# Gated edge messages, segment sums into nodes, and normalised node update

A Trainium2 kernel in raw Bass, and a series of changes to it. Each change is traced through the code, then its result is given.

A node phase prepares rows in `x_sb`, which the sync queue stores to `gather_table`, and fills `aggT`. The edge loop then runs over units of four 128-edge tiles. The sync queue loads attributes into the `raw` ring, the tensor engine runs two layers through `LA` and `LB`, the scalar engine applies Relu, GpSimd gathers source rows into `hx`, and the vector engine gates the second layer's output and adds the gathered rows. One-hot matmuls sum the messages of seven units into an `SG` bank, and finished node tiles are updated between units. Semaphores counted per unit or per tile order the engines, and `s_o1`, with `s_oa` for `hx`, guards the buffers allocated in the space that `x_sb` gives up.

## The inputs

The reference program's inputs, by name, type and shape:

~~~text
x: float32 [6250, 256]
src: int32 [206250]
dst: int32 [206250]
edge_attr_65: float32 [206250, 65]
L0_gnn_W_e1: float32 [256, 64]
L0_gnn_b_e1: float32 [256]
L0_gnn_W_e2: float32 [256, 256]
L0_gnn_b_e2: float32 [256]
L0_gnn_W_le: float32 [256, 256]
L0_gnn_b_le: float32 [256]
L0_gnn_W_g1: float32 [256, 256]
L0_gnn_b_g1: float32 [256]
L0_gnn_ln_g: float32 [256]
L0_gnn_ln_b: float32 [256]
L0_gnn_W_g2: float32 [256, 256]
L0_gnn_b_g2: float32 [256]
~~~

## The kernel

This version passes the check below. Parts that the changes do not touch are left out, as marked.

~~~python
import concourse.bass as bass
from concourse import mybir
from contextlib import ExitStack
F32 = mybir.dt.float32
F32R = mybir.dt.float32r
I32 = mybir.dt.int32
ALU = mybir.AluOpType
ACT = mybir.ActivationFunctionType
AX = mybir.AxisListType
N = 6250
E = 206250
D = 256
F = 64
EPS = 1e-05
P = 128
NT = 49
NP = NT * P
LAST = N - (NT - 1) * P
ST = 125
NS = E // ST
TILES = (E + P - 1) // P
FULL = E // P
TAIL = E - FULL * P
UNITS = TILES // 4
GU = 7
GROUPS = (UNITS + GU - 1) // GU
GE = GU * 4 * P
TOP = NP - P
NR = 8
NX = 4
NW = 1
LEAD = 3
FUSE = 7
SPLIT = 9
EDGES = 1
LATE = 8
FIRST = 8
ASIDE = 4
COUNT = 12
OWN = 9
HOLD = 2
NXT = 3
TILE_AFTER = {g: 6 * ((g - 3) // GU) + (g - 3) % GU for g in range(3, GROUPS) if (g - 3) % GU < GU - 1}
NEED = 8
NODE_GROUPS = [(4 * g, min(4, NT - 4 * g)) for g in range((NT + 3) // 4)]
def gnn(nc, x, src, dst, src_m, dst_m, pol_m, pol, first, attrT, attr_m, W_e1T, b_e1, b_e1r, W_e2, b_e2, W_leT, b_le,
        W_g1T, b_g1, ln_g, ln_b, W_g2T, b_g2, out):
    ctx = ExitStack()
    with ctx:
        tables = nc.dram_tensor("gather_table", [NP, D], F32, kind="Internal").ap()
        aggd = nc.dram_tensor("aggregate_table", [NP + P, D], F32, kind="Internal").ap()
        def sb(name, shape, dt=F32, c=ctx):
            return c.enter_context(nc.sbuf_tensor(name, shape, dt))
        def sem(name, c=ctx):
            return c.enter_context(nc.semaphore(name))
        bank = [ctx.enter_context(nc.psum_tensor(f"bank{i}", [P, 512], F32)) for i in range(8)]
        ident = sb("ident", [P, P])
        ones = sb("ones", [P, P])
        iota = sb("iota", [P, P])
        aggT = sb("aggT", [P, 2, NP])
        w1 = sb("w1", [P, D])
        c2r = sb("c2r", [P, D], F32R)
        g1r = sb("g1r", [P, D], F32R)
        g2r = sb("g2r", [P, D], F32R)
        onr = sb("onr", [P, P], F32R)
        eps = sb("eps", [P, 1])
        sidx = sb("sidx", [P, TILES], I32)
        slot = sb("slot", [P, TILES])
        gt = sb("gt", [P, TILES])
        base = sb("base", [P, GROUPS])
        base_i = sb("base_i", [1, GROUPS], I32)
        flag_i = sb("flag_i", [1, 1], I32)
        b1 = sb("b1", [P, 2])
        wc = sb("wc", [P, 2, D])
        c2 = sb("c2", [P, D])
        ble = sb("ble", [P, D])
        lng = sb("lng", [P, 2])
        lnb = sb("lnb", [P, 2])
        wg1 = sb("wg1", [P, 2, D])
        wg2 = sb("wg2", [P, 2, D])
        st = sb("st", [P, NT, 6])
        mv = sb("mv", [P, NT, 2])
        rs = sb("rs", [P, NT])
        def setup(c):
            we2 = sb("we2", [P, 2, D], F32, c)
            wle = sb("wle", [P, 2, D], F32, c)
            bg1 = sb("bg1", [1, D], F32, c)
            bg2 = sb("bg2", [1, D], F32, c)
            be2 = sb("be2", [P, 2], F32, c)
            iota_i = sb("iota_i", [P, P], I32, c)
            dst_i = sb("dst_i", [P, TILES], I32, c)
            first_i = sb("first_i", [P, GROUPS], I32, c)
            need_i = sb("need_i", [P, NEED, GU], I32, c)
            need = sb("need", [P, GROUPS], F32, c)
            low2 = sb("low2", [P, 5], F32, c)
            bad = sb("bad", [P, 1], F32, c)
            s_w = sem("s_w", c)
            s_i = sem("s_i", c)
            s_m = sem("s_m", c)
            s_io = sem("s_io", c)
            s_z = sem("s_zp", c)
            s_c = sem("s_c", c)
            s_v = sem("s_v", c)
            s_bad = sem("s_bad", c)
            s_f = sem("s_f", c)
            loads = [
                (w1[0:F, :], W_e1T), (w1[F:P, :], W_e1T),
                (b1[:, :], b_e1),
                (we2[:, :, :], W_e2.rearrange("(k p) n -> p k n", p=P)),
                (be2[:, :], b_e2),
                (wle[:, :, :], W_leT.rearrange("(k p) n -> p k n", p=P)),
                (bg1[:, :], b_g1[None, :]),
                (lng[:, :], ln_g),
                (lnb[:, :], ln_b),
                (bg2[:, :], b_g2[None, :]),
            ]
            edges = [
                (dst_i[:, 0:FULL], dst_m), (dst_i[0:TAIL, FULL:TILES], dst[FULL * P:E][:, None]),
                (sidx[:, 0:FULL], src_m), (sidx[0:TAIL, FULL:TILES], src[FULL * P:E][:, None]),
                (gt[:, 0:FULL], pol_m), (gt[0:TAIL, FULL:TILES], pol[FULL * P:E][:, None]),
                (first_i[:, :], first[None, :].broadcast_to([P, GROUPS])),
            ]
            def weights(eng):
                for dst_ap, src_ap in loads:
                    eng.dma_start(dst_ap, src_ap).then_inc(s_w, 16)
            def indices(eng):
                eng.wait_ge(s_z, 3)
                for dst_ap, src_ap in edges:
                    eng.dma_start(dst_ap, src_ap).then_inc(s_i, 16)
            def gpsimd(eng):
                eng.memset(dst_i[:, FULL:TILES], 2 * NP).then_inc(s_z, 1)
                eng.memset(sidx[:, FULL:TILES], 0).then_inc(s_z, 1)
                eng.memset(gt[:, FULL:TILES], 0.0).then_inc(s_z, 1)
                eng.memset(ones[:, :], 1.0).then_inc(s_m, 1)
                eng.memset(onr[:, :].bitcast(F32), 1.0).then_inc(s_m, 1)
                eng.memset(c2r[:, :].bitcast(F32), 0.0).then_inc(s_m, 1)
                eng.memset(g1r[:, :].bitcast(F32), 0.0).then_inc(s_m, 1)
                eng.memset(g2r[:, :].bitcast(F32), 0.0).then_inc(s_m, 1)
                eng.iota(iota_i[:, :], pattern=[[1, P]], base=0, channel_multiplier=0).then_inc(s_io, 1)
# ... lines 140 to 143 left out
            def fuse(eng):
                eng.wait_ge(s_w, 16 * len(loads))
                for k in range(2):
                    for m in range(2):
                        eng.matmul(bank[0][:, D * k:D * k + D], we2[:, m, P * k:P * k + P], wle[:, m, :],
                                   start=(m == 0), stop=(m == 1))
                for m in range(2):
                    last = eng.matmul(bank[1][:, 0:D], be2[:, m:m + 1].broadcast_to([P, P]), wle[:, m, :],
                                      start=(m == 0), stop=(m == 1))
                last.then_inc(s_c, 1)
            def count_bad(eng):
                eng.wait_ge(s_bad, 1)
                eng.wait_ge(s_m, 5)
                eng.matmul(bank[6][0:1, D:D + 1], bad[:, 0:1], ones[:, 0:1], start=True, stop=True).then_inc(s_f, 1)
            n = [0]
            def link(eng, ins):
                n[0] += 1
                ins.then_inc(s_v, 1)
                eng.wait_ge(s_v, n[0])
            def vector(eng):
# ... lines 164 to 168 left out
                eng.wait_ge(s_c, 1)
                eng.tensor_copy(wc[:, :, :], bank[0][:, :].rearrange("p (k n) -> p k n", k=2))
                link(eng, eng.tensor_copy(c2[:, :], bank[1][:, 0:D]))
                yield
# ... lines 173 to 221 left out
            def flag(eng):
                eng.wait_ge(s_f, 1)
                eng.tensor_copy(flag_i[:, :], bank[6][0:1, D:D + 1]).then_inc(s_fl, 1)
# ... lines 225 to 228 left out
        def nodes(c, tag, s_o1, s_o, again, cx):
# ... lines 230 to 232 left out
            G = len(NODE_GROUPS)
# ... lines 234 to 245 left out
            def loads(eng):
                for g, (t, n) in enumerate(NODE_GROUPS[:-1]):
                    eng.dma_start(x_sb[:, t:t + n, :],
                                  x[t * P:(t + n) * P, :].rearrange("(t p) d -> p t d", p=P)).then_inc(s_x[g], 16)
                    if g == 0:
                        eng.dma_start(ble[:, :], b_le[None, :].broadcast_to([P, D])).then_inc(s_bl, 16)
                eng.wait_ge(s_z, 1)
                eng.dma_start(x_sb[0:LAST, NT - 1, :], x[(NT - 1) * P:N, :]).then_inc(s_x[-1], 16)
            def stores(eng):
                for g, (t, n) in enumerate(NODE_GROUPS):
                    eng.wait_ge(s_hb, g + 1)
                    eng.dma_start(tables[t * P:(t + n) * P, :].rearrange("(t p) d -> p t d", p=P),
                                  x_sb[:, t:t + n, :]).then_inc(s_o1 if g < FIRST else s_o, 16)
                    yield g
            def vector(eng):
                eng.memset(x_sb[96:P, NT - 1, :], 0.0).then_inc(s_z, 1)
                def finish_group(g):
                    t, n = NODE_GROUPS[g]
                    eng.wait_ge(s_sq, g + 1)
                    eng.reciprocal(rs[:, t:t + n], rs[:, t:t + n]).then_inc(s_rs, 1)
                    eng.wait_ge(s_rs, g + 1)
                    eng.scalar_tensor_tensor(out=nb[:, t:t + n], in0=mv[:, t:t + n, 0], scalar=-1.0,
                                             in1=rs[:, t:t + n], op0=ALU.mult, op1=ALU.mult).then_inc(s_n, 1)
# ... lines 269 to 284 left out
            def scalar(eng):
                def evacuate(g):
                    t, n = NODE_GROUPS[g]
                    eng.wait_ge(s_t, g + 1)
                    for k in range(2):
                        last = eng.copy(aggT[:, k, t * P:(t + n) * P], bank[4 + 2 * (g % 2) + k][:, 0:n * P])
                    last.then_inc(s_e, 1)
                eng.wait_ge(s_id, 3)
                def root(g):
                    t, n = NODE_GROUPS[g]
                    eng.wait_ge(s_ag, g + 1)
                    eng.activation(rs[:, t:t + n], mv[:, t:t + n, 1], ACT.Sqrt, bias=eps[:, 0:1]).then_inc(s_sq, 1)
                root(0)
                for g, (t, n) in enumerate(NODE_GROUPS):
# ... lines 299 to 304 left out
                    for j in range(n):
                        last = eng.activation(h[:, g % 2, j, :], x_sb[:, t + j, :], ACT.Relu,
                                              bias=nb[:, t + j:t + j + 1], scale=rs[:, t + j:t + j + 1])
                    last.then_inc(s_h, 1)
                    if g == 0:
# ... lines 310 to 342 left out
        s_oa = sem("s_oa")
        s_o1 = sem("s_o1")
        s_wg = sem("s_wg")
        s_wt = sem("s_wt")
        s_sl = sem("s_sl")
        s_gb = sem("s_gb")
        s_fl = sem("s_fl")
        r_load = [sem(f"r_load{i}") for i in range(NR)]
        r_l1 = sem("r_l1")
        n_o = sem("n_o")
        early = ExitStack()
        raw = sb("raw", [P, NR, 256], F32, early)
        def loaded(eng, u):
            eng.wait_ge(r_load[u % NR], 16 * (u // NR + 1))
        def load_raw(eng, u):
            eng.dma_start(raw[:, u % NR, :], attr_m[u, :, :]).then_inc(r_load[u % NR], 16)
        def nodes_again():
            with ExitStack() as c:
# ... lines 361 to 364 left out
                def _(eng):
                    eng.wait_ge(n_o, 16 * NT)
                    b["loads"](eng)
                    for _ in b["stores"](eng):
                        pass
                    eng.wait_ge(s_ob, 16 * len(NODE_GROUPS))
                @block.scalar
                def _(eng):
                    for _ in b["scalar"](eng):
                        pass
                @block.gpsimd
                def _(eng):
                    for _ in b["gpsimd"](eng):
                        pass
                @block.tensor
                def _(eng):
                    for _ in b["tensor"](eng):
                        pass
                @block.vector
                def _(eng):
                    eng.wait_ge(n_o, 16 * NT)
                    for _ in b["vector"](eng):
                        pass
        def edge_path():
            with ExitStack() as c:
                a = setup(c)
                mhl = sb("mhl", [P, 2, 4, 2, D], F32R, c)
                mh = mhl[:, :, :, 0, :]
                ml = mhl[:, :, :, 1, :]
                with ExitStack() as cx:
                    b = nodes(c, "a", s_o1, s_oa, 0, cx)
                hh = sb("hh", [P, 2, 2, 2, D], F32, c)
                oh = sb("oh", [P, 3, 4, P], F32R, c)
                xt = sb("xt", [P, NXT, D], F32, c)
                sb("apart", [P, D], F32, c)
                agw = sb("agw", [P, 2, D], F32, c)
                hn = sb("hn", [P, 2, D], F32, c)
                rt = sb("rt", [P, 2, 2, P], F32, c)
                hx = sb("hx", [P, NX, 4, D], F32, c)
                r_hx = [sem(f"r_hx{i}", c) for i in range(4 * NX)]
                r_hh = sem("r_hh", c)
                r_l2 = sem("r_l2", c)
                r_sd = sem("r_sd", c)
                r_t = sem("r_t", c)
                r_mh = sem("r_mh", c)
                r_ml = sem("r_ml", c)
                r_oh = sem("r_oh", c)
                r_sg = sem("r_sg", c)
                r_ev = sem("r_ev", c)
                n_x = [sem(f"n_x{i}", c) for i in range(NXT)]
                n_up = sem("n_up", c)
                n_st = sem("n_st", c)
                n_ag = sem("n_ag", c)
                n_sq = sem("n_sq", c)
                n_rs = sem("n_rs", c)
                n_hn = sem("n_hn", c)
                n_tu = sem("n_tu", c)
                n_rt = sem("n_rt", c)
                n_dn = sem("n_dn", c)
                n_y = sem("n_y", c)
                r_tr = sem("r_tr", c)
                r_ad = sem("r_ad", c)
                LA = [bank[0], bank[1]]
                LB = [bank[2], bank[3], bank[4], bank[5]]
                SG = [bank[6], bank[7]]
                def after(t):
                    return min(GU * (t // 6) + t % 6 + 3, GROUPS - 1)
                def home(t):
                    return LA[0] if t == NT - 1 else SG[after(t) % 2]
                def rows(t):
                    return LAST if t == NT - 1 else P
                def seeds(u):
                    return 2 * (u - 2)
                block = c.enter_context(nc.Block())
                @block.sync
                def _(eng):
                    def x_load(t):
                        if t >= NXT:
                            eng.wait_ge(n_o, 16 * (t - NXT + 1))
                        eng.dma_start(xt[0:rows(t), t % NXT, :], x[t * P:t * P + rows(t), :]).then_inc(n_x[t % NXT], 16)
                    def store(t):
                        eng.wait_ge(n_y, t + 1)
                        eng.dma_start(out[t * P:t * P + rows(t), :], xt[0:rows(t), t % NXT, :]).then_inc(n_o, 16)
# ... lines 448 to 451 left out
                    for g in b["stores"](eng):
                        if g == EDGES:
                            a["indices"](eng)
                        if g == LATE:
                            load_raw(eng, 2)
                            load_raw(eng, 3)
                    for u in range(4, NR):
                        load_raw(eng, u)
                    eng.dma_start(wg1[:, :, :], W_g1T.rearrange("(k p) n -> p k n", p=P)).then_inc(s_wg, 16)
                    eng.dma_start(wg2[:, :, :], W_g2T.rearrange("(k p) n -> p k n", p=P)).then_inc(s_wg, 16)
                    eng.wait_ge(s_o1, 16 * FIRST)
                    for t in range(NXT):
                        x_load(t)
                    place = {GU * g + 27: t for g, t in TILE_AFTER.items()}
                    done = 0
                    for n in range(NR, UNITS):
                        eng.wait_ge(r_l1, 2 * (n - NR) + 2)
                        load_raw(eng, n)
                        if n in place:
                            done = place[n] + 1
                            if done >= 2:
                                x_load(done + 1)
                            store(done - 1)
                    for t in range(done, NT):
                        if t >= 1 and t + 2 < NT:
                            x_load(t + 2)
                        store(t)
                @block.gpsimd
                def _(eng):
                    a["gpsimd"](eng)
                    for _ in b["gpsimd"](eng):
                        pass
                    eng.wait_ge(a["s_i"], a["n_i"])
                    eng.wait_ge(s_o1, 16 * FIRST)
                    eng.wait_ge(s_oa, 16 * (len(NODE_GROUPS) - FIRST))
                    for u in range(UNITS):
                        if u >= NX and u % NW == 0:
                            eng.wait_ge(r_t, 2 * (u + NW - 1 - NX) + 2)
                        if u >= LEAD:
                            eng.wait_ge(r_l2, 2 * (u - LEAD) + 2)
                        for j in range(4):
                            t = 4 * u + j
                            eng.indirect_dma_start(out=hx[:, u % NX, j, :], out_offset=None, in_=tables,
                                                   in_offset=bass.IndirectOffsetOnAxis(ap=sidx[:, t:t + 1], axis=0)
                                                   ).then_inc(r_hx[t % (4 * NX)], 16)
                @block.scalar
                def _(eng):
                    def hidden_high(u):
                        if u >= 2:
                            eng.wait_ge(r_l2, 2 * (u - 2) + 2)
                        for q in range(2):
                            eng.wait_ge(r_l1, 2 * u + q + 1)
                            for k in range(2):
                                last = eng.activation(hh[:, u % 2, q, k, :], LA[q][:, D * k:D * k + D], ACT.Relu,
                                                      bias=b1[:, k:k + 1])
                            last.then_inc(r_hh, 1)
                    def seed(u):
                        eng.wait_ge(r_ml, 2 * (u - 2) + 2)
                        for q in range(2):
                            eng.copy(LB[(2 * u + q) % 4][:, :].rearrange("p (j n) -> p j n", j=2),
                                     c2[:, :].rearrange("p (a n) -> p a n", a=1).broadcast_to([P, 2, D])).then_inc(r_sd, 1)
                    def message_high(u, q):
                        if u >= 2:
                            eng.wait_ge(r_sg, u - 1)
                        eng.wait_ge(r_t, 2 * u + q + 1)
                        eng.activation(mh[:, u % 2, 2 * q:2 * q + 2, :],
                                       LB[(2 * u + q) % 4][:, :].rearrange("p (j n) -> p j n", j=2),
                                       ACT.Relu).then_inc(r_mh, 1)
                    def window_out(g):
                        eng.wait_ge(r_sg, min(GU * g + GU, UNITS))
                        if g >= 2:
                            eng.wait_ge(r_tr, g - 1)
                        eng.copy(agw[:, g % 2, :], SG[g % 2][:, 0:D]).then_inc(r_ev, 1)
                    def root(t):
                        eng.wait_ge(n_ag, t + 1)
                        eng.activation(rs[:, t:t + 1], mv[:, t:t + 1, 1], ACT.Sqrt, bias=eps[:, 0:1]).then_inc(n_sq, 1)
                    def lift(t):
                        eng.wait_ge(n_tu, t + 1)
                        if t == 0:
                            eng.wait_ge(a["s_w"], a["n_w"])
                        if t >= 2:
                            eng.wait_ge(n_dn, t - 1)
                        for k in range(2):
                            last = eng.activation(rt[:, t % 2, k, :], home(t)[:, D + k * P:D + k * P + P], ACT.Relu,
                                                  bias=lnb[:, k:k + 1], scale=lng[:, k:k + 1])
                        last.then_inc(n_rt, 1)
                    eng.wait_ge(b["s_id"], 1)
# ... lines 539 to 541 left out
                    eng.wait_ge(a["s_w"], a["n_w"])
                    eng.wait_ge(s_o1, 16 * FIRST)
                    hidden_high(0)
                    eng.wait_ge(s_wt, 1)
# ... lines 546 to 567 left out
                def _(eng):
                    def onehot(u):
                        if u >= 3:
                            eng.wait_ge(r_sg, u - 2)
                        eng.tensor_tensor(oh[:, u % 3, :, :],
                                          iota[:, :].rearrange("p (a n) -> p a n", a=1).broadcast_to([P, 4, P]),
                                          slot[:, 4 * u:4 * u + 4].rearrange("p (j n) -> p j n", n=1).broadcast_to([P, 4, P]),
                                          ALU.is_equal).then_inc(r_oh, 1)
                    def total(u, q):
                        eng.wait_ge(r_l2, 2 * u + q + 1)
                        for j in range(2):
                            t = 4 * u + 2 * q + j
                            eng.wait_ge(r_hx[t % (4 * NX)], 16 * (t // (4 * NX) + 1))
                            b = LB[(2 * u + q) % 4][:, D * j:D * j + D]
                            last = eng.scalar_tensor_tensor(out=b, in0=b, scalar=gt[:, t:t + 1],
                                                            in1=hx[:, u % NX, 2 * q + j, :],
                                                            op0=ALU.mult, op1=ALU.add)
                        last.then_inc(r_t, 1)
# ... lines 586 to 605 left out
                    def stats(t):
                        eng.wait_ge(n_up, t + 1)
                        eng.bn_stats(st[:, t, :], home(t)[:, 0:D]).then_inc(n_st, 1)
                    def moments(t):
                        eng.wait_ge(n_st, t + 1)
                        eng.bn_aggr(mv[:, t, :], st[:, t, :]).then_inc(n_ag, 1)
                    def invert(t):
                        eng.wait_ge(n_sq, t + 1)
                        eng.reciprocal(rs[:, t:t + 1], rs[:, t:t + 1]).then_inc(n_rs, 1)
                    def norm(t):
                        eng.wait_ge(n_rs, t + 1)
                        if t >= 2:
                            eng.wait_ge(n_tu, t - 1)
                        eng.tensor_scalar(hn[:, t % 2, :], home(t)[:, 0:D], mv[:, t, 0:1], rs[:, t:t + 1],
                                          ALU.subtract, ALU.mult).then_inc(n_hn, 1)
                    def finish(t):
                        eng.wait_ge(n_dn, t + 1)
                        eng.wait_ge(n_x[t % NXT], 16 * (t // NXT + 1))
                        r = rows(t)
                        eng.tensor_tensor(xt[0:r, t % NXT, :], home(t)[0:r, 0:D], xt[0:r, t % NXT, :],
                                          ALU.add).then_inc(n_y, 1)
                    own = a["vector"](eng)
                    for step in b["vector"](eng):
                        if OWN <= step < OWN + 3:
                            next(own)
                    for _ in own:
                        pass
                    own = a["edges"](eng)
                    next(own)
                    next(own)
                    aside = a["aside"](eng)
                    for _ in own:
                        pass
                    eng.wait_ge(s_sl, 1)
                    eng.wait_ge(s_o1, 16 * FIRST)
                    onehot(0)
                    for u in range(UNITS):
                        t = TILE_AFTER.get(u // GU - 1)
                        if u % GU == 4 and t is not None:
                            stats(t)
                        if u % GU == 5 and t is not None:
                            norm(t)
                        total(u, 0)
                        if u % GU == 4 and t is not None:
                            moments(t)
                        total(u, 1)
                        if u % GU == 0 and u // GU - 2 in TILE_AFTER:
                            finish(TILE_AFTER[u // GU - 2])
                        message_low(u)
                        if u + 1 < UNITS:
                            onehot(u + 1)
                        if u % GU == 4 and t is not None:
                            invert(t)
                        if u % GU == 2 and u >= GU:
                            window_add(u // GU - 1)
                        if u >= ASIDE:
                            next(aside, None)
                        if u == COUNT + 1:
                            a["flag"](eng)
                    stats(NT - 3)
                    moments(NT - 3)
                    window_add(GROUPS - 1)
                    invert(NT - 3)
                    norm(NT - 3)
                    for t in (NT - 2, NT - 1):
                        stats(t)
                        moments(t)
                    for t in (NT - 2, NT - 1):
                        invert(t)
                        norm(t)
                    finish(NT - 3)
                    finish(NT - 2)
                    finish(NT - 1)
                @block.tensor
                def _(eng):
                    c2w = c2r[:, :].rearrange("p (a n) -> p a n", a=1).broadcast_to([P, 2, D])
                    def first_layer(u):
                        if u == 0:
                            eng.wait_ge(s_wt, 1)
                        loaded(eng, u)
                        if u >= 1:
                            eng.wait_ge(r_hh, 2 * (u - 1) + 2)
                        for k in range(2):
                            for h in range(2):
                                last = eng.matmul(LA[h][:, D * k:D * k + D], w1[F * h:F * h + F, k * P:k * P + P],
                                                  raw[F * h:F * h + F, u % NR, :], start=True, stop=True)
                                if k == 1:
                                    last.then_inc(r_l1, 1)
                    def second_layer(u):
                        eng.wait_ge(r_hh, 2 * u + 2)
                        if u == 1:
                            eng.wait_ge(b["s_e"], len(NODE_GROUPS))
                        for q in range(2):
                            seeded = u >= 2
                            if seeded:
                                eng.wait_ge(r_sd, seeds(u) + q + 1)
                            else:
                                eng.matmul(LB[(2 * u + q) % 4][:, :], onr[:, :], c2w, start=True, stop=False)
                            for j in range(2):
                                o = LB[(2 * u + q) % 4][:, D * j:D * j + D]
                                for k in range(2):
                                    last = eng.matmul(o, hh[:, u % 2, q, k, j * P:j * P + P], wc[:, k, :],
                                                      start=False, stop=(j == 1 and k == 1), skip_group_check=seeded)
                            last.then_inc(r_l2, 1)
                    def segment(u):
                        g = u // GU
                        eng.wait_ge(r_ml, 2 * u + 2)
                        if u % GU == 0 and g - 2 in TILE_AFTER:
                            eng.wait_ge(n_y, TILE_AFTER[g - 2] + 1)
                        elif u % GU == 0 and g >= 2:
                            eng.wait_ge(r_ad, g - 1)
                        if u == 2 * GU:
                            eng.wait_ge(s_fl, 1)
                        ends = u % GU == GU - 1 or u == UNITS - 1
                        for j in range(4):
                            for i in range(2):
                                last = eng.matmul(SG[g % 2][:, 0:D], oh[:, u % 3, j, :], mhl[:, u % 2, j, i, :],
                                                  start=(u % GU == 0 and j == 0 and i == 0), stop=(ends and j == 3 and i == 1))
                        last.then_inc(r_sg, 1)
                    def window_turn(g):
                        eng.wait_ge(r_ev, g + 1)
                        for k in range(2):
                            last = eng.transpose(SG[g % 2][:, D + k * P:D + k * P + P], agw[:, g % 2, k * P:k * P + P], ident[:, :])
                        last.then_inc(r_tr, 1)
                    def up(t, k):
                        if k == 0:
                            if t == 0:
                                eng.wait_ge(s_wg, 32)
                                eng.wait_ge(s_gb, 1)
                            eng.wait_ge(r_ad, after(t) + 1)
                            eng.matmul(home(t)[:, 0:D], onr[:, :], g1r[:, :], start=True, stop=False)
                        last = eng.matmul(home(t)[:, 0:D], aggT[:, k, t * P:t * P + P], wg1[:, k, :], start=False, stop=(k == 1))
                        if k == 1:
                            last.then_inc(n_up, 1)
                    def turn(t):
                        eng.wait_ge(n_hn, t + 1)
                        for k in range(2):
                            last = eng.transpose(home(t)[:, D + k * P:D + k * P + P], hn[:, t % 2, k * P:k * P + P], ident[:, :])
                        last.then_inc(n_tu, 1)
                    def down(t, k):
                        if k == 0:
                            eng.wait_ge(n_rt, t + 1)
                            eng.matmul(home(t)[:, 0:D], onr[:, :], g2r[:, :], start=True, stop=False)
                        last = eng.matmul(home(t)[:, 0:D], rt[:, t % 2, k, :], wg2[:, k, :], start=False, stop=(k == 1))
                        if k == 1:
                            last.then_inc(n_dn, 1)
# ... lines 752 to 789 left out
        def general_path(tag):
            with ExitStack() as c:
                zz = sb(f"zz{tag}", [P, 2, D], F32, c)
                raw = sb(f"raw{tag}", [F, ST], F32, c)
                pl = sb(f"pol{tag}", [ST, 1], F32, c)
                gate = sb(f"gate{tag}", [ST, 1], F32, c)
# ... lines 796 to 821 left out
                    def _(eng):
                        eng.memset(zz[:, :, :], 0.0).then_inc(s0, 1)
                        eng.wait_ge(s2, 1)
                        eng.tensor_copy(tr[:, :], tr_i[:, :])
                    @block.gpsimd
                    def _(eng):
                        eng.memset(low[:, :], 1.0).then_inc(s1, 1)
                        eng.iota(tr_i[:, :], pattern=[[0, 1]], base=NP, channel_multiplier=1).then_inc(s2, 1)
                        eng.wait_ge(s1, 1)
                        eng.affine_select(out=low[:, :], in_=low[:, :], compare_op=ALU.is_gt, fill=0.0,
                                          base=0, pattern=[[-1, P]], channel_multiplier=1)
                    @block.sync
                    def _(eng):
                        eng.wait_ge(s0, 1)
                        for t in range(0, NT + 1, 2):
                            eng.dma_start(aggd[t * P:(t + 2) * P, :].rearrange("(t p) d -> p t d", p=P),
                                          zz[:, :, :]).then_inc(s3, 16)
                        eng.wait_ge(s3, 16 * len(range(0, NT + 1, 2)))
# ... lines 840 to 850 left out
                with nc.Fori(0, NS) as i:
                    with nc.Block() as block:
                        @block.sync
                        def _(eng):
                            for s in every:
                                eng.sem_clear(s)
                        @block.gpsimd
                        def _(eng):
                            eng.dma_reset(range(sg.num, sg.num + 1))
                            eng.dma_reset(range(s_sc.num, s_sc.num + 1))
                            eng.sem_clear(sg)
                            eng.sem_clear(s_sc)
                    with nc.Block() as block:
                        @block.sync
                        def _(eng):
                            e0 = i * ST
                            eng.dma_start(raw[:, :], attrT[1:1 + F, bass.ds(e0, ST)]).then_inc(sl, 16)
                            eng.dma_start(pl[:, :], pol[bass.ds(e0, ST)][:, None]).then_inc(sl, 16)
                            eng.dma_start(si[:, :], src[bass.ds(e0, ST)][:, None]).then_inc(sl, 16)
                            eng.dma_start(di[:, :], dst[bass.ds(e0, ST)][:, None]).then_inc(sl, 16)
                            eng.dma_start(dbi[:, :], dst[bass.ds(e0, ST)][None, :].broadcast_to([ST, ST])).then_inc(sl, 16)
                        @block.gpsimd
                        def _(eng):
                            eng.wait_ge(sl, 80)
                            eng.indirect_dma_start(out=hx[:, :], out_offset=None, in_=tables,
                                                   in_offset=bass.IndirectOffsetOnAxis(ap=si[:, 0:1], axis=0)).then_inc(sg, 16)
                            eng.wait_ge(s_ss, 1)
                            eng.indirect_dma_start(out=aggd,
                                                   out_offset=bass.IndirectOffsetOnAxis(ap=ti[:, 0:1], axis=0),
                                                   in_=ssum[:, :], in_offset=None, compute_op=ALU.add).then_inc(s_sc, 16)
                            eng.wait_ge(s_sc, 16)
                        @block.tensor
                        def _(eng):
                            eng.wait_ge(sl, 80)
                            for k in range(2):
                                last = eng.matmul(bank[k][:, 0:ST], w1[0:F, k * P:k * P + P], raw[:, :], start=True, stop=True)
                            last.then_inc(s_l1, 1)
                            eng.wait_ge(s_hid, 1)
                            for k in range(2):
                                eng.matmul(bank[2][0:ST, 0:D], hid[:, k, :], wc[:, k, :], start=(k == 0), stop=False)
                            eng.matmul(bank[2][0:ST, 0:D], ones[0:1, 0:ST], c2[0:1, :], start=False, stop=True).then_inc(s_l2, 1)
                            eng.wait_ge(s_ms, 1)
                            eng.matmul(bank[3][0:ST, 0:D], eq[:, :], msr[:, :], start=True, stop=True).then_inc(s_sum, 1)
                        @block.scalar
                        def _(eng):
                            eng.wait_ge(s_l1, 1)
                            for k in range(2):
                                last = eng.activation(hid[:, k, :], bank[k][:, 0:ST], ACT.Relu, bias=b1[:, k:k + 1])
                            last.then_inc(s_hid, 1)
                        @block.vector
                        def _(eng):
                            n = [0]
                            def link(ins):
                                n[0] += 1
                                ins.then_inc(s_v, 1)
                                eng.wait_ge(s_v, n[0])
# ... lines 907 to 931 left out
                    def _(eng):
                        for t in range(NT):
                            if t >= 2:
                                eng.wait_ge(s_at, t - 1)
                            eng.dma_start(ag[:, t % 2, :], aggd[t * P:(t + 1) * P, :]).then_inc(s_al[t % 2], 16)
                    @block.tensor
                    def _(eng):
                        for t in range(NT):
                            eng.wait_ge(s_al[t % 2], 16 * (t // 2 + 1))
                            if t >= 2:
                                eng.wait_ge(s_ad, t - 1)
                            for k in range(2):
                                last = eng.transpose(bank[t % 2][:, k * P:k * P + P], ag[:, t % 2, k * P:k * P + P], ident[:, :])
                            last.then_inc(s_at, 1)
                    @block.vector
                    def _(eng):
                        for t in range(NT):
                            eng.wait_ge(s_at, t + 1)
                            to = aggT[:, :, t * P:(t + 1) * P]
                            eng.tensor_tensor(to, bank[t % 2][:, 0:2 * P].rearrange("p (k n) -> p k n", k=2), to,
                                              ALU.add).then_inc(s_ad, 1)
        def node_update():
            with ExitStack() as c:
# ... lines 955 to 969 left out
                def rows(t):
                    return LAST if t == NT - 1 else P
                @block.sync
                def _(eng):
                    for t in range(NT):
                        r = rows(t)
                        if t >= 1:
                            eng.wait_ge(u_o, 16 * t)
                        eng.dma_start(xt[0:r, :], x[t * P:t * P + r, :]).then_inc(u_x, 16)
                        eng.wait_ge(u_y, t + 1)
                        eng.dma_start(out[t * P:t * P + r, :], xt[0:r, :]).then_inc(u_o, 16)
                    eng.wait_ge(u_o, 16 * NT)
                @block.tensor
                def _(eng):
                    for t in range(NT):
                        if t >= 1:
                            eng.wait_ge(u_hn, t)
                        eng.matmul(bank[0][:, 0:D], onr[:, :], g1r[:, :], start=True, stop=False)
                        eng.matmul(bank[0][:, 0:D], aggT[:, 0, t * P:t * P + P], wg1[:, 0, :], start=False, stop=False)
                        eng.matmul(bank[0][:, 0:D], aggT[:, 1, t * P:t * P + P], wg1[:, 1, :], start=False,
                                   stop=True).then_inc(u_up, 1)
                        eng.wait_ge(u_hn, t + 1)
                        if t >= 1:
# ... lines 993 to 997 left out
                        if t >= 1:
                            eng.wait_ge(u_y, t)
                        eng.matmul(bank[2][:, 0:D], onr[:, :], g2r[:, :], start=True, stop=False)
                        eng.matmul(bank[2][:, 0:D], rt[:, 0, :], wg2[:, 0, :], start=False, stop=False)
                        eng.matmul(bank[2][:, 0:D], rt[:, 1, :], wg2[:, 1, :], start=False, stop=True).then_inc(u_dn, 1)
                @block.scalar
                def _(eng):
                    for t in range(NT):
                        eng.wait_ge(u_ag, t + 1)
                        eng.activation(rs[:, t:t + 1], mv[:, t:t + 1, 1], ACT.Sqrt, bias=eps[:, 0:1]).then_inc(u_sq, 1)
                        eng.wait_ge(u_tu, t + 1)
                        if t >= 1:
                            eng.wait_ge(u_dn, t)
                        for k in range(2):
                            last = eng.activation(rt[:, k, :], bank[1][:, k * P:k * P + P], ACT.Relu,
                                                  bias=lnb[:, k:k + 1], scale=lng[:, k:k + 1])
                        last.then_inc(u_rt, 1)
                @block.vector
# ... lines 1016 to 1032 left out
        def stored():
            with nc.Block() as block:
                @block.sync
                def _(eng):
                    eng.wait_ge(n_o, 16 * NT)
# ... lines 1038 to 1045 left out
def kernel(**inputs):
# ... lines 1047 to 1055 left out
    data = [
# ... lines 1057 to 1060 left out
        ("attrT", _np.ascontiguousarray(w["edge_attr_65"].T)), ("attr_m", attr_m),
        ("W_e1T", _np.ascontiguousarray(w[p + "W_e1"].T)), ("b_e1", w[p + "b_e1"].reshape(2, P).T), ("b_e1r", w[p + "b_e1"]),
        ("W_e2", w[p + "W_e2"]), ("b_e2", w[p + "b_e2"].reshape(2, P).T),
        ("W_leT", _np.ascontiguousarray(w[p + "W_le"].T)), ("b_le", w[p + "b_le"]),
# ... lines 1065 to 1070 left out
    for name, a in data:
        a = _np.ascontiguousarray(a)
        arrays[f"in_{name}"] = a
        args.append(nc.dram_tensor(f"in_{name}", a.shape, _mybir.dt.from_np(a.dtype), kind="ExternalInput").ap())
    o = nc.dram_tensor("out_0", (N, D), _mybir.dt.float32, kind="ExternalOutput").ap()
# ... lines 1076 to 1079 left out
~~~

## The check

Each version is built for the chip and then run in the instruction-level simulator with its race detector on. The run must end, and the outputs must be finite and agree with the reference within bounds. A version can fail by a data race (a PSUM bank conflict among them), a semaphore race, a deadlock, NaN or inf, wrong values, a read of memory that it has not written, or a refusal by the build. The simulator fills memory that was never written with NaN and refuses most reads of bytes that still belong to an earlier tile.

## Change 1, to the kernel above

~~~diff
--- before.py
+++ after.py
@@ -26,10 +26,11 @@
 GROUPS = (UNITS + GU - 1) // GU
 GE = GU * 4 * P
 TOP = NP - P
-NR = 8
+NR = 6
 NX = 4
 NW = 1
 LEAD = 3
+NM = 4
 FUSE = 7
 SPLIT = 9
 EDGES = 1
~~~

The change shrinks the `raw` ring from eight slots to six, with its `r_load` semaphores, and adds a constant `NM` that no printed line uses. Two things are to be checked: whether every `load_raw` refill waits on `r_l1` until `first_layer` has read that slot's previous unit, and whether each `store` in the sync queue waits for an `n_y` reachable with the units already loaded.

With `NR = 6`, unit `n` uses slot `n % 6` and `r_load[n % 6]`. The printed loads without a refill wait are units 2 and 3 at `LATE`, then `range(4, NR)`, which is 4 and 5, so they share no slot. From unit 6 on, the queue runs `eng.wait_ge(r_l1, 2 * (n - NR) + 2)`. `first_layer` raises `r_l1` twice per unit, on its last two matmuls, and matmuls complete in program order. The count therefore means unit n - 6, the slot's previous owner, has been read.

For `t = TILE_AFTER[g]` with 7g + 27 below `UNITS`, `store(t)` stands behind the load of unit 7g + 27. `finish(t)`, which raises `n_y`, stands in vector iteration 7g + 14, thirteen units earlier. That load has already waited for `first_layer(7g + 21)`, and the six units after it are issued. Tile `t`'s `x_load` is also issued, since `x_load(done + 1)` runs two tiles ahead of its store. Nothing queued behind the store is needed for `n_y`: through `r_hh`, `r_l2`, `r_sd` and `r_ml`, `first_layer(7g + 21)` already stands behind `message_low(7g + 16)`, which the vector engine runs after `finish(t)`.

Verdict: it passes the check.

Result: the version passed the check.

## Change 2, to the kernel above

~~~diff
--- before.py
+++ after.py
@@ -637,7 +637,6 @@
                     for _ in own:
                         pass
                     eng.wait_ge(s_sl, 1)
-                    eng.wait_ge(s_o1, 16 * FIRST)
                     onehot(0)
                     for u in range(UNITS):
                         t = TILE_AFTER.get(u // GU - 1)
~~~

The change removes the vector engine's wait on `s_o1` that stood between its `s_sl` wait and `onehot(0)`. Two things are to be checked: whether `onehot(0)` writes `oh` only after the stores to `tables` have read any `x_sb` bytes beneath it, and whether later vector writes to `hn` and `xt` stay ordered after those stores through `r_l2` and the scalar engine's `s_o1` wait.

The buffers of `cx` are released when its block closes, and `hh` and then `oh` are allocated next. `hh` takes 8 KiB per partition, so `oh` begins 8 KiB into the space that `x_sb`, 49 KiB, occupied. `stores` reads `x_sb` by DMA and raises `s_o1` by 16 for each of groups 0 to 7. Directly ahead of `onehot(0)` there now stands `eng.wait_ge(s_sl, 1)`, and `stores` never raises `s_sl`. The index loads are queued at `EDGES = 1`, after group 1's store. The stores of groups 2 to 7 are issued behind them, so landed indices say nothing about those reads.

`norm` writes `hn` and `finish` writes `xt` after `total(0, 0)`, which waits on `r_l2`. `second_layer(0)` waits on `r_hh`, and `hidden_high(0)` follows the scalar engine's `eng.wait_ge(s_o1, 16 * FIRST)`. Those writes stay ordered.

`onehot(0)` precedes that chain. It writes `oh` while a store can still be reading the same bytes, so one-hot values can reach `tables`.

Verdict: it fails with a data race.

Result: the version failed with a data race.

~~~text
RaceCondition: Single-core race (core 0)
WRITE(oh) without proper synchronization with prior op READ(x_sba) that updates s_o1 to 48, but this WRITE only waited on s_o1 >= 32. The prior op is SDMA packets on HWDGE queue of SP (qSPDynamicHW) engines 0,1,2,3,4,5,6,7,8,9,10,11,12,13,14,15 (#35 on engine 0).
Prior Instruction I-92 :  SP DMACopy wait:S[s_hba]>=3 out=[dt.float32@gather_table_set+262144:[[256, 128], [32768, 4], [1, 256]]] in=[dt.float32@x_sba_set+2048:[[12544, 128], [256, 4], [1, 256]]] queue=qSPDynamicHW mode=Copy oob_is_err=True cce_op=AluOpType.bypass single_packet=False ant_dge_precooked=True  update:S[s_o1]+=16
[cut]
~~~

## Change 3, to the kernel above

~~~diff
--- before.py
+++ after.py
@@ -393,7 +393,7 @@
                 ml = mhl[:, :, :, 1, :]
                 with ExitStack() as cx:
                     b = nodes(c, "a", s_o1, s_oa, 0, cx)
-                hh = sb("hh", [P, 2, 2, 2, D], F32, c)
+                hh = sb("hh", [P, 2, 2, 512], F32, c)
                 oh = sb("oh", [P, 3, 4, P], F32R, c)
                 xt = sb("xt", [P, NXT, D], F32, c)
                 sb("apart", [P, D], F32, c)
@@ -499,12 +499,9 @@
                     def hidden_high(u):
                         if u >= 2:
                             eng.wait_ge(r_l2, 2 * (u - 2) + 2)
-                        for q in range(2):
-                            eng.wait_ge(r_l1, 2 * u + q + 1)
-                            for k in range(2):
-                                last = eng.activation(hh[:, u % 2, q, k, :], LA[q][:, D * k:D * k + D], ACT.Relu,
-                                                      bias=b1[:, k:k + 1])
-                            last.then_inc(r_hh, 1)
+                        for k in range(2):
+                            eng.wait_ge(r_l1, 2 * u + k + 1)
+                            eng.activation(hh[:, u % 2, k, :], LA[k][:, :], ACT.Relu, bias=b1[:, k:k + 1]).then_inc(r_hh, 1)
                     def seed(u):
                         eng.wait_ge(r_ml, 2 * (u - 2) + 2)
                         for q in range(2):
@@ -637,7 +634,6 @@
                     for _ in own:
                         pass
                     eng.wait_ge(s_sl, 1)
-                    eng.wait_ge(s_o1, 16 * FIRST)
                     onehot(0)
                     for u in range(UNITS):
                         t = TILE_AFTER.get(u // GU - 1)
@@ -685,12 +681,13 @@
                         loaded(eng, u)
                         if u >= 1:
                             eng.wait_ge(r_hh, 2 * (u - 1) + 2)
-                        for k in range(2):
-                            for h in range(2):
-                                last = eng.matmul(LA[h][:, D * k:D * k + D], w1[F * h:F * h + F, k * P:k * P + P],
-                                                  raw[F * h:F * h + F, u % NR, :], start=True, stop=True)
-                                if k == 1:
-                                    last.then_inc(r_l1, 1)
+                        for i in range(4):
+                            h = i % 2
+                            k = (1 - h) if i < 2 else h
+                            last = eng.matmul(LA[k][:, D * h:D * h + D], w1[F * h:F * h + F, k * P:k * P + P],
+                                              raw[F * h:F * h + F, u % NR, :], start=True, stop=True)
+                            if i >= 2:
+                                last.then_inc(r_l1, 1)
                     def second_layer(u):
                         eng.wait_ge(r_hh, 2 * u + 2)
                         if u == 1:
@@ -703,8 +700,9 @@
                                 eng.matmul(LB[(2 * u + q) % 4][:, :], onr[:, :], c2w, start=True, stop=False)
                             for j in range(2):
                                 o = LB[(2 * u + q) % 4][:, D * j:D * j + D]
+                                e0 = (2 * q + j) * P
                                 for k in range(2):
-                                    last = eng.matmul(o, hh[:, u % 2, q, k, j * P:j * P + P], wc[:, k, :],
+                                    last = eng.matmul(o, hh[:, u % 2, k, e0:e0 + P], wc[:, k, :],
                                                       start=False, stop=(j == 1 and k == 1), skip_group_check=seeded)
                             last.then_inc(r_l2, 1)
                     def segment(u):
~~~

The change regroups `LA` and `hh` by hidden half `k`, with one 512-column activation per half, and drops the vector engine's `s_o1` wait before `onehot(0)`. Two things are to be checked: whether each `r_l1` increment follows both matmuls into the `LA` bank that `hidden_high` then reads, and whether `onehot(0)` writes `oh` only after stores have read any `x_sb` bytes beneath it.

The four matmuls are `i = 0`: `h = 0`, `k = 1`; `i = 1`: `h = 1`, `k = 0`; `i = 2`: `h = 0`, `k = 0`; `i = 3`: `h = 1`, `k = 1`. Matmuls complete in program order, so the increment at `i = 2` follows both writes of `LA[0]` and the one at `i = 3` both of `LA[1]`. The counts match `hidden_high`.

The writes themselves clash. `i = 1` has its weights at partitions 64 to 127 and `i = 2` at 0 to 63, so they are different row tiles, back to back, and both write all 128 partitions of `LA[0]`. The Trainium skill's PSUM page says different row tiles may not access one bank at the same time and that software must order them. No wait stands between them, and at 256 columns the chip raises `PSUM_COLLISION`.

`onehot(0)` has also lost its `s_o1` wait, a second race on `oh`. It is likely met later: before `onehot(0)` the vector engine runs `a["vector"]`, `b["vector"]`, `a["edges"]` and the `s_sl` wait, while `first_layer(0)` itself waits for `s_wt` and its load.

Verdict: it fails with a data race.

Result: the version failed with a data race.

~~~text
PsumBankConflict: PSUM bank conflict (core 0): PE WRITE(bank0) and the earlier PE WRITE(bank0) both use PSUM bank 0, partitions 0-31, and nothing orders them: the earlier instruction is PE instruction #106 and engine PE is only synchronized with PE instructions through #94. PSUM collision: two Tensor Engine matmuls from different row tiles (stationary operands at SBUF partitions 64 and 0, tiling mode 64x128) write the same PSUM bank quadrant (partitions 0-127 and 0-127) without ordering. The PE array runs different row tiles of one tiling mode concurrently; on trn2 this is NRT error 1004 (PSUM_COLLISION) at 4 or more fp32 columns per matmul and silently wrong sums at 1-2 columns. Order the two with a semaphore wait, or put them on different banks. (neuron-cc's scheduler fences such pairs, in a pass concourse does not run; Tile serializes the accesses to each PSUM bank.)
[cut]
~~~
